# Set-up stage of the graph kernel: staging x whole in the accumulators' memory, clearing the tables in parts, and two banks for the spread inverse counts

A Trainium2 kernel in raw Bass, reviewed for correctness before it was run.

## The reference

~~~python
import numpy as np
import jax
import jax.numpy as jnp
def _softmax(x, axis=-1):
    return jax.nn.softmax(x, axis=axis)
def _gelu(x):
    return jax.nn.gelu(x, approximate=True)
def _silu(x):
    return jax.nn.silu(x)
def _sigmoid(x):
    return jax.nn.sigmoid(x)
def _layernorm(x, axis=-1, eps=1e-05):
    m = jnp.mean(x, axis=axis, keepdims=True)
    v = jnp.var(x, axis=axis, keepdims=True)
    return (x - m) / jnp.sqrt(v + eps)
def _scatter_add(tgt, idx, src, axis=0):
    return tgt.at[idx].add(src)
def _segment_sum(src, seg, n):
    return jax.ops.segment_sum(src, seg, n)
kernel_name = 'mk_gnn_resnorm_d2_gnn_r8_0943e0'
def setup_inputs(seed: int=0):
    np.random.seed(seed)
    _w = jnp.asarray
    def _rec_inputs():
        import jax
        import jax.numpy as jnp
        _gk = jax.random.key(seed)
        x = -0.000202 + 1 * jax.random.normal(jax.random.fold_in(_gk, 1), (12500, 64), jnp.float32)
        src = jax.random.randint(jax.random.fold_in(_gk, 2), (200000,), 0, 12500, jnp.int32)
        dst = jax.random.randint(jax.random.fold_in(_gk, 3), (200000,), 0, 12500, jnp.int32)
        _o = jnp.argsort(dst, stable=True)
        src = src[_o]
        dst = dst[_o]
        edge_attr_32 = 0.000155561 + 1.00019 * jax.random.normal(jax.random.fold_in(_gk, 12), (200000, 32), jnp.float32)
        return (x, src, dst, edge_attr_32)
    x, src, dst, edge_attr_32 = _rec_inputs()
    def _L0_gnn_setup():
        import jax, jax.numpy as jnp
        import numpy as np
        N_NODES = 12500
        N_EDGES = 150000
        N_FEAT = 64
        N_EDGE_FEAT = 32
        HIDDENS = 128
        N_TARGETS = 64
        def _glorot(key, fan_in, fan_out):
            lim = 1.0 / np.sqrt(fan_in)
            return jax.random.uniform(key, (fan_in, fan_out), jnp.float32, -lim, lim)
        def _mlp(h, W1, b1, W2, b2):
            h = jax.nn.leaky_relu(h @ W1 + b1, negative_slope=0.01)
            return h @ W2 + b2
        key = jax.random.key(seed)
        ks = jax.random.split(key, 20)
        inp = {'x': jax.random.normal(ks[0], (N_NODES, N_FEAT), jnp.float32), 'edge_index': jax.random.randint(ks[1], (2, N_EDGES), 0, N_NODES, jnp.int32), 'edge_attr': jax.random.normal(ks[2], (N_EDGES, N_EDGE_FEAT), jnp.float32), 'u': jax.random.normal(ks[3], (1,), jnp.float32), 'batch': jnp.zeros((N_NODES,), jnp.int32)}
        din = N_FEAT + N_EDGE_FEAT
        inp['W1f'] = _glorot(ks[4], din, HIDDENS)
        inp['b1f'] = jnp.zeros((HIDDENS,), jnp.float32)
        inp['W2f'] = _glorot(ks[5], HIDDENS, N_TARGETS)
        inp['b2f'] = jnp.zeros((N_TARGETS,), jnp.float32)
        inp['W1p'] = _glorot(ks[6], din, HIDDENS)
        inp['b1p'] = jnp.zeros((HIDDENS,), jnp.float32)
        inp['W2p'] = _glorot(ks[7], HIDDENS, N_TARGETS)
        inp['b2p'] = jnp.zeros((N_TARGETS,), jnp.float32)
        inp['Wc1'] = _glorot(ks[8], 2 * N_TARGETS, HIDDENS)
        inp['bc1'] = jnp.zeros((HIDDENS,), jnp.float32)
        inp['Wc2'] = _glorot(ks[9], HIDDENS, N_TARGETS)
        inp['bc2'] = jnp.zeros((N_TARGETS,), jnp.float32)
        return inp
    _L0_gnn_all = _L0_gnn_setup()
    _L0_gnn_in = {k: v for k, v in _L0_gnn_all.items() if k in ('u', 'W1f', 'b1f', 'W2f', 'b2f', 'W1p', 'b1p', 'W2p', 'b2p', 'Wc1', 'bc1', 'Wc2', 'bc2')}
    del _L0_gnn_all
    def _L1_gnn_setup():
        import jax, jax.numpy as jnp
        import numpy as np
        N_NODES = 12500
        N_EDGES = 200000
        IN_DIM = 64
        HID = 64
        EPS = 1e-12
        def _sage_layer(x, src, dst, deg_inv, Wl, bl, Wr):
            n = x.shape[0]
            agg = jax.ops.segment_sum(x[src], dst, num_segments=n) * deg_inv
            h = agg @ Wl.T + bl + x @ Wr.T
            norm = jnp.maximum(jnp.linalg.norm(h, axis=-1, keepdims=True), EPS)
            return jax.nn.relu(h / norm)
        key = jax.random.key(seed)
        ks = jax.random.split(key, 8)
        x = jax.random.normal(ks[0], (N_NODES, IN_DIM), dtype=jnp.float32)
        edge_index = jax.random.randint(ks[1], (2, N_EDGES), 0, N_NODES, dtype=jnp.int64)
        s = 1.0 / np.sqrt(IN_DIM)
        Wl0 = jax.random.uniform(ks[2], (HID, IN_DIM), jnp.float32, -s, s)
        bl0 = jnp.zeros((HID,), jnp.float32)
        Wr0 = jax.random.uniform(ks[3], (HID, IN_DIM), jnp.float32, -s, s)
        sh = 1.0 / np.sqrt(HID)
        Wl1 = jax.random.uniform(ks[4], (HID, HID), jnp.float32, -sh, sh)
        bl1 = jnp.zeros((HID,), jnp.float32)
        Wr1 = jax.random.uniform(ks[5], (HID, HID), jnp.float32, -sh, sh)
        return {'x': x, 'edge_index': edge_index, 'Wl0': Wl0, 'bl0': bl0, 'Wr0': Wr0, 'Wl1': Wl1, 'bl1': bl1, 'Wr1': Wr1}
    _L1_gnn_all = _L1_gnn_setup()
    _L1_gnn_in = {k: v for k, v in _L1_gnn_all.items() if k in ('Wl0', 'bl0', 'Wr0', 'Wl1', 'bl1', 'Wr1')}
    del _L1_gnn_all
    return {'x': x, 'src': src, 'dst': dst, 'edge_attr_32': edge_attr_32, 'L0_gnn_u': _L0_gnn_in['u'], 'L0_gnn_W1f': _L0_gnn_in['W1f'], 'L0_gnn_b1f': _L0_gnn_in['b1f'], 'L0_gnn_W2f': _L0_gnn_in['W2f'], 'L0_gnn_b2f': _L0_gnn_in['b2f'], 'L0_gnn_W1p': _L0_gnn_in['W1p'], 'L0_gnn_b1p': _L0_gnn_in['b1p'], 'L0_gnn_W2p': _L0_gnn_in['W2p'], 'L0_gnn_b2p': _L0_gnn_in['b2p'], 'L0_gnn_Wc1': _L0_gnn_in['Wc1'], 'L0_gnn_bc1': _L0_gnn_in['bc1'], 'L0_gnn_Wc2': _L0_gnn_in['Wc2'], 'L0_gnn_bc2': _L0_gnn_in['bc2'], 'L1_gnn_Wl0': _L1_gnn_in['Wl0'], 'L1_gnn_bl0': _L1_gnn_in['bl0'], 'L1_gnn_Wr0': _L1_gnn_in['Wr0'], 'L1_gnn_Wl1': _L1_gnn_in['Wl1'], 'L1_gnn_bl1': _L1_gnn_in['bl1'], 'L1_gnn_Wr1': _L1_gnn_in['Wr1']}
def reference(x, src, dst, edge_attr_32, L0_gnn_u, L0_gnn_W1f, L0_gnn_b1f, L0_gnn_W2f, L0_gnn_b2f, L0_gnn_W1p, L0_gnn_b1p, L0_gnn_W2p, L0_gnn_b2p, L0_gnn_Wc1, L0_gnn_bc1, L0_gnn_Wc2, L0_gnn_bc2, L1_gnn_Wl0, L1_gnn_bl0, L1_gnn_Wr0, L1_gnn_Wl1, L1_gnn_bl1, L1_gnn_Wr1):
    import jax
    import jax.numpy as jnp
    def _L0_gnn_ref(x, edge_index, edge_attr, u, batch, W1f, b1f, W2f, b2f, W1p, b1p, W2p, b2p, Wc1, bc1, Wc2, bc2):
        import jax, jax.numpy as jnp
        import numpy as np
        N_NODES = 12500
        N_EDGES = 150000
        N_FEAT = 64
        N_EDGE_FEAT = 32
        HIDDENS = 128
        N_TARGETS = 64
        def _glorot(key, fan_in, fan_out):
            lim = 1.0 / np.sqrt(fan_in)
            return jax.random.uniform(key, (fan_in, fan_out), jnp.float32, -lim, lim)
        def _mlp(h, W1, b1, W2, b2):
            h = jax.nn.leaky_relu(h @ W1 + b1, negative_slope=0.01)
            return h @ W2 + b2
        n_nodes = x.shape[0]
        n1, n2 = (edge_index[0], edge_index[1])
        future_in = jnp.concatenate([x[n2], edge_attr], axis=1)
        future_out = _mlp(future_in, W1f, b1f, W2f, b2f)
        future_agg = jax.ops.segment_sum(future_out, n1, num_segments=n_nodes)
        past_in = jnp.concatenate([x[n1], edge_attr], axis=1)
        past_out = _mlp(past_in, W1p, b1p, W2p, b2p)
        past_sum = jax.ops.segment_sum(past_out, n2, num_segments=n_nodes)
        counts = jax.ops.segment_sum(jnp.ones((past_out.shape[0],), x.dtype), n2, num_segments=n_nodes)
        past_agg = past_sum / jnp.maximum(counts, 1.0)[:, None]
        flow = jnp.concatenate([past_agg, future_agg], axis=1)
        out = _mlp(flow, Wc1, bc1, Wc2, bc2)
        return out + x
    def _L1_gnn_ref(x, edge_index, Wl0, bl0, Wr0, Wl1, bl1, Wr1):
        import jax, jax.numpy as jnp
        import numpy as np
        N_NODES = 12500
        N_EDGES = 200000
        IN_DIM = 64
        HID = 64
        EPS = 1e-12
        def _sage_layer(x, src, dst, deg_inv, Wl, bl, Wr):
            n = x.shape[0]
            agg = jax.ops.segment_sum(x[src], dst, num_segments=n) * deg_inv
            h = agg @ Wl.T + bl + x @ Wr.T
            norm = jnp.maximum(jnp.linalg.norm(h, axis=-1, keepdims=True), EPS)
            return jax.nn.relu(h / norm)
        src, dst = (edge_index[0], edge_index[1])
        deg = jax.ops.segment_sum(jnp.ones((src.shape[0],), x.dtype), dst, num_segments=x.shape[0])
        deg_inv = (1.0 / jnp.maximum(deg, 1.0))[:, None]
        h = _sage_layer(x, src, dst, deg_inv, Wl0, bl0, Wr0)
        h = _sage_layer(h, src, dst, deg_inv, Wl1, bl1, Wr1)
        return h
    edge_index = jnp.stack([src, dst])
    batch0 = jnp.zeros((12500,), jnp.int32)
    x = _layernorm(x + _L0_gnn_ref(x, edge_index, edge_attr_32, L0_gnn_u, batch0, L0_gnn_W1f, L0_gnn_b1f, L0_gnn_W2f, L0_gnn_b2f, L0_gnn_W1p, L0_gnn_b1p, L0_gnn_W2p, L0_gnn_b2p, L0_gnn_Wc1, L0_gnn_bc1, L0_gnn_Wc2, L0_gnn_bc2), axis=-1)
    x = _layernorm(x + _L1_gnn_ref(x, edge_index, L1_gnn_Wl0, L1_gnn_bl0, L1_gnn_Wr0, L1_gnn_Wl1, L1_gnn_bl1, L1_gnn_Wr1), axis=-1)
    return x
_drawn_inputs = setup_inputs
def setup_inputs(seed=0):
    import zlib
    import numpy as np
    out = dict(_drawn_inputs(seed))
    spreads = {'L0_gnn_b1f': (0.0, 0.1),
     'L0_gnn_b2f': (0.0, 0.1),
     'L0_gnn_b1p': (0.0, 0.8),
     'L0_gnn_b2p': (0.0, 0.8),
     'L0_gnn_bc1': (0.0, 0.358),
     'L0_gnn_bc2': (0.0, 0.1),
     'L1_gnn_bl0': (0.0, 0.8),
     'L1_gnn_bl1': (0.0, 0.1)}
    factors = {'L0_gnn_W1p': 8.0, 'L0_gnn_W2p': 3.815, 'L1_gnn_Wl0': 4.344}
    for name, (base, spread) in spreads.items():
        noise = np.random.default_rng([zlib.crc32(name.encode()), seed]).standard_normal(out[name].shape)
        drawn = base * np.exp(spread * noise) if base else spread * noise
        out[name] = jnp.asarray(drawn.astype(out[name].dtype))
    for name, factor in factors.items():
        out[name] = (out[name] * factor).astype(out[name].dtype)
    return out
~~~

## The kernel before

This version passed the check below.

Parts that the change does not touch are left out, as marked.

~~~python
from contextlib import ExitStack
import concourse.bass as bass
from concourse import mybir
F32 = mybir.dt.float32
I32 = mybir.dt.int32
ALU = mybir.AluOpType
ACT = mybir.ActivationFunctionType
AX_X = mybir.AxisListType.X
P = 128
N = 12500
E = 200000
D = 64
DE = 32
H = 128
TILES = 4
GROUP = TILES * P
GROUPS = -(-E // GROUP)
LAST = E - GROUP
OVERLAP = (GROUPS - 1) * GROUP - LAST
PAIRS = (GROUPS - 1) // 2
W = 64
NW = N + W
CH = 500
CP, CQ = 125, 4
CHUNKS = N // CH
NB = 3
ROWS = 12800
ZCOLS = ROWS * D // P
XFIRST = 6
LOADS = [98, 98, 98, GROUPS - 3 * 98]
EPS_LN = 1e-5
EPS_NORM = 1e-12
SLOPE = 0.01
def build(nc, x, src, dst, ea, W1f, b1f, W2f, b2f, W1p, b1p, W2p, b2p, Wc1, bc1, Wc2, bc2,
          Wl0, bl0, Wr0, Wl1, bl1, Wr1, out):
    future = [nc.dram_tensor(f"future{q}", [ROWS, D], F32).ap() for q in range(TILES)]
    xT = nc.dram_tensor("xT", [D, NW], F32).ap()
    x1 = nc.dram_tensor("x1", [N, D], F32).ap()
    h1 = nc.dram_tensor("h1", [N, D], F32).ap()
    ctx = ExitStack()
    with ctx:
        def sb(name, shape, dt=F32):
            return ctx.enter_context(nc.sbuf_tensor(name, shape, dt))
        stage = [ExitStack()]
        def tmp(name, shape, dt=F32):
            return stage[0].enter_context(nc.sbuf_tensor(name, shape, dt))
        stage_sems = []
        def tsem(name):
            stage_sems.append(stage[0].enter_context(nc.semaphore(name)))
# ... lines 50 to 60 left out
        def ps(name, shape):
            return ctx.enter_context(nc.psum_tensor(name, shape, F32))
        def sem(name):
            return ctx.enter_context(nc.semaphore(name))
        bank = [ps(f"bank{i}", [P, 512]) for i in range(8)]
        acc = sb("acc", [P, NW])
        cnt = sb("cnt", [D, NW])
        ident = sb("ident", [P, P])
        mean = sb("mean", [D, D])
        triu = sb("triu", [P, P])
        ones = sb("ones", [P, D])
        window = sb("window", [P, W])
        window_i = sb("window_i", [P, W], I32)
        dump = sb("dump", [P, 1])
        dump_i = sb("dump_i", [P, 1], I32)
        eps = sb("eps", [P, 1])
        w1px = sb("w1px", [D + 1, H])
        w1fx = sb("w1fx", [D, H])
        w1pe = sb("w1pe", [W + DE, H])
        w2f = sb("w2f", [H, D])
        w2p = sb("w2p", [H, D])
        b2frow = sb("b2frow", [P, D])
        b2pcol = sb("b2pcol", [D, 1])
        wc1 = sb("wc1", [2 * D, H])
        bc1col = sb("bc1col", [H, 1])
        wc2 = sb("wc2", [H, D])
        bc2col = sb("bc2col", [D, 1])
        wc2c = sb("wc2c", [H, D])
        xc = sb("xc", [D + 1, D])
        wlr = sb("wlr", [D, 2, 2 * D])
        wlrT = sb("wlrT", [2 * D, 2, D])
        blrow = sb("blrow", [CP, 2, D])
        inv = sb("inv", [CP, CHUNKS, CQ])
        src_i = sb("src_i", [P, GROUPS + 1, TILES], I32)
        rel0 = sb("rel0", [P, GROUPS, TILES])
# ... lines 96 to 100 left out
        rounds_i = sb("rounds_i", [1, 1], I32)
        s_const = sem("s_const")
        s_weights = sem("s_weights")
        s_iota = sem("s_iota")
        def row(v):
            return v.rearrange("(a n) -> a n", a=1)
        def col1(v):
            return v.rearrange("(n a) -> n a", a=1)
        WEIGHTS = [
            (w1px[0:D, :], W1p[0:D, :]), (w1px[D:D + 1, :], row(b1p)), (w1fx[:, :], W1f[0:D, :]),
            (w1pe[W:W + DE, :], W1p[D:D + DE, :]), (w2f[:, :], W2f), (w2p[:, :], W2p),
            (b2frow[:, :], row(b2f).to_broadcast([P, D])), (b2pcol[:, :], col1(b2p)),
            (wc1[:, :], Wc1), (bc1col[:, :], col1(bc1)), (wc2[:, :], Wc2), (bc2col[:, :], col1(bc2)),
            (wlr[:, 0, 0:D], Wl0), (wlr[:, 0, D:2 * D], Wr0), (wlr[:, 1, 0:D], Wl1), (wlr[:, 1, D:2 * D], Wr1),
            (blrow[:, 0, :], row(bl0).to_broadcast([CP, D])), (blrow[:, 1, :], row(bl1).to_broadcast([CP, D])),
        ]
        def natural(t):
            return t.rearrange("k (p q) -> k q p", q=CQ)
        def slots(t):
            return t.rearrange("k (q p) -> k q p", q=CQ)
        src_g = tmp("src_g", [98, 4, GROUP], I32)
        dst_g = tmp("dst_g", [98, 4, GROUP], I32)
        src_f = src_g[:, :, :].bitcast(F32)
        dst_f = dst_g[:, :, :].bitcast(F32)
        low = tmp("low", [98, 4])
        high = tmp("high", [98, 4])
        span = tmp("span", [98, 4])
        spans = tmp("spans", [1, GROUPS])
        widest = tmp("widest", [1, 1])
        widest_i = tmp("widest_i", [1, 1], I32)
        more_i = tmp("more_i", [1, 1], I32)
        lastrows = LOADS[3]
        parts = [(0, 98, 0, 3), (0, lastrows, 3, 4)]
        zero = tmp("zero", [P, ZCOLS // 2])
        xin = tmp("xin", [CP, NB, CQ * D])
        chunkT = tmp("chunkT", [D, NB, CH])
        centre = tmp("centre", [D, D])
        wc2T = tmp("wc2T", [D, H])
        x_c = x.rearrange("(c p q) d -> c p (q d)", p=CP, q=CQ)
        (s_float, s_ext, s_rel, s_turn, s_turned, s_rowt, s_row, s_clear, s_centre, s_wt, s_wtc, s_wc,
         sA_zero, sA_t, sA_T) = [tsem(f"set{i}") for i in range(15)]
        sA_zeroed = sem("sA_zeroed")
        s_idx = [tsem(f"s_idx{i}") for i in range(2)]
        sA_x = [tsem(f"sA_x{b}") for b in range(NB)]
        sA_xT = [sem(f"sA_xT{b}") for b in range(NB)]
        with nc.Block() as block:
            @block.sync
            def _(sp):
                def load_x(c):
                    if c >= NB:
                        sp.wait_ge(sA_t, c - NB + 1)
                    sp.dma_start(xin[:, c % NB, :], x_c[c]).then_inc(sA_x[c % NB], 16)
                def store_x(c):
                    sp.wait_ge(sA_T, c + 1)
                    sp.dma_start(xT[:, c * CH:(c + 1) * CH], chunkT[:, c % NB, :]).then_inc(sA_xT[c % NB], 16)
                for c in range(NB):
                    load_x(c)
                for t in range(CHUNKS + 1):
                    if NB <= t + 2 < CHUNKS:
                        load_x(t + 2)
                    if t >= 1:
                        store_x(t - 1)
                    if t < len(WEIGHTS):
                        to, frm = WEIGHTS[t]
                        sp.dma_start(to, frm).then_inc(s_weights, 16)
                for b in range(NB):
                    sp.wait_ge(sA_xT[b], 16 * len(range(b, CHUNKS, NB)))
            @block.gpsimd
            def _(pool):
                nc.gpsimd.memset(ident[:, :], 0.0).then_inc(s_iota, 1)
                nc.gpsimd.memset(triu[:, :], 1.0).then_inc(s_iota, 1)
                nc.gpsimd.memset(ones[:, :], 1.0).then_inc(s_const, 1)
                nc.gpsimd.memset(mean[:, :], 1.0 / D).then_inc(s_const, 1)
                nc.gpsimd.memset(eps[:, :], EPS_LN).then_inc(s_const, 1)
                nc.gpsimd.iota(window_i[:, :], pattern=[[1, W]], base=0, channel_multiplier=0).then_inc(s_iota, 1)
                nc.gpsimd.iota(dump_i[:, :], pattern=[[0, 1]], base=N, channel_multiplier=1).then_inc(s_iota, 1)
                pool.wait_ge(s_iota, 4)
                nc.gpsimd.affine_select(out=ident[:, :], in_=ident[:, :], compare_op=ALU.not_equal, fill=1.0,
                                        base=0, pattern=[[-1, P]], channel_multiplier=1).then_inc(s_const, 1)
                nc.gpsimd.memset(zero[:, :], 0.0).then_inc(sA_zero, 1)
                nc.gpsimd.affine_select(out=triu[:, :], in_=triu[:, :], compare_op=ALU.is_ge, fill=0.0,
                                        base=0, pattern=[[1, P]], channel_multiplier=-1).then_inc(s_const, 1)
                nc.gpsimd.tensor_copy(window[:, :], window_i[:, :]).then_inc(s_const, 1)
                nc.gpsimd.tensor_copy(dump[:, :], dump_i[:, :]).then_inc(s_const, 1)
                pool.wait_ge(sA_zero, 1)
                for q in range(TILES):
                    half = future[q].rearrange("(h p r) d -> h p (r d)", h=2, p=P)
                    for h in range(2):
                        pool.dma_start(half[h], zero[:, :]).then_inc(sA_zeroed, 16)
                pool.dma_start(xT[:, N:NW], zero[0:D, 0:W]).then_inc(sA_zeroed, 16)
                nc.gpsimd.memset(acc[:, :], 0.0).then_inc(s_clear, 1)
                nc.gpsimd.memset(cnt[:, :], 0.0).then_inc(s_clear, 1)
                pool.wait_ge(sA_zeroed, 16 * (2 * TILES + 1))
            @block.scalar
            def _(act):
                for k, (a, to) in enumerate(((dst, dst_g), (src, src_g))):
                    g0 = 0
                    for c, size in enumerate(LOADS):
                        full = size - (c == 3)
                        act.dma_start(to[0:full, c, :], a[g0 * GROUP:(g0 + full) * GROUP].rearrange(
                            "(g e) -> g e", e=GROUP)).then_inc(s_idx[k], 16)
                        g0 += size
                    act.dma_start(to[lastrows - 1:lastrows, 3, :],
                                  a[LAST:E].rearrange("(g e) -> g e", e=GROUP)).then_inc(s_idx[k], 16)
                for c in range(CHUNKS):
                    if c >= NB:
                        act.wait_ge(sA_xT[c % NB], 16 * (c // NB))
                    act.wait_ge(sA_t, c + 1)
                    act.copy(natural(chunkT[:, c % NB, :]), slots(bank[c % 2][0:D, 0:CH])).then_inc(sA_T, 1)
            @block.tensor
            def _(pe):
                def turn_x(c):
                    pe.wait_ge(sA_x[c % NB], 16 * (c // NB + 1))
                    if c >= 2:
                        pe.wait_ge(sA_T, c - 1)
                    for q in range(CQ):
                        last = pe.transpose(bank[c % 2][0:D, q * CP:(q + 1) * CP],
                                            xin[:, c % NB, q * D:(q + 1) * D], ident[0:CP, 0:CP])
                    last.then_inc(sA_t, 1)
                def turn_indices(k, frm, c):
                    size = LOADS[c]
                    if k >= 2:
                        pe.wait_ge(s_turned, k - 1)
                    v = frm[0:size, c, :].rearrange("g (p q) -> g q p", q=TILES)
                    for q in range(TILES):
                        last = pe.transpose(bank[2 + k % 2][:, q * size:(q + 1) * size], v[:, q, :],
                                            ident[0:size, 0:size])
                    last.then_inc(s_turn, 1)
                pe.wait_ge(s_const, 7)
                for c in range(XFIRST):
# ... lines 231 to 237 left out
                for c, size in enumerate(LOADS):
                    pe.transpose(bank[4][0:1, g0:g0 + size], low[0:size, c:c + 1], ident[0:size, 0:size])
                    last = pe.transpose(bank[5][0:1, g0:g0 + size], span[0:size, c:c + 1], ident[0:size, 0:size])
                    g0 += size
                last.then_inc(s_rowt, 1)
                for c in range(XFIRST + 8, CHUNKS):
                    turn_x(c)
                pe.wait_ge(s_weights, 16 * len(WEIGHTS))
                for k in range(4):
                    pe.transpose(bank[6][0:D, k * D:(k + 1) * D], wlr[:, k // 2, (k % 2) * D:(k % 2 + 1) * D],
                                 ident[0:D, 0:D])
                pe.transpose(bank[6][0:D, 2 * H:3 * H], wc2[:, :], ident[:, :]).then_inc(s_wt, 1)
                pe.wait_ge(s_wtc, 1)
                pe.wait_ge(s_centre, 1)
                pe.matmul(bank[7][:, 0:D], wc2T[:, :], centre[:, :], start=True, stop=True)
                pe.matmul(bank[7][0:1, D:2 * D], bc2col[:, :], centre[:, :], start=True, stop=True).then_inc(s_wc, 1)
            @block.vector
            def _(dve):
# ... lines 256 to 273 left out
                dve.wait_ge(s_const, 7)
                dve.tensor_tensor(centre[:, :], ident[0:D, 0:D], mean[:, :], ALU.subtract).then_inc(s_centre, 1)
                dve.wait_ge(s_centre, 1)
                dve.tensor_scalar(xc[0:D, :], centre[:, :], 2.0, None, ALU.mult)
                k = 0
                g0 = 0
                for c, size in enumerate(LOADS):
                    for to in (rel0, src_i):
                        dve.wait_ge(s_turn, k + 1)
                        t = bank[2 + k % 2][:, 0:TILES * size].rearrange("p (q g) -> p q g", q=TILES)
                        dve.tensor_copy(to[:, g0:g0 + size, :].rearrange("p g q -> p q g"), t).then_inc(s_turned, 1)
                        k += 1
                    g0 += size
# ... lines 287 to 289 left out
                dve.wait_ge(s_rowt, 1)
                dve.tensor_copy(base0[:, :], bank[4][0:1, 0:GROUPS]).then_inc(s_turned, 1)
                dve.tensor_copy(spans[:, :], bank[5][0:1, 0:GROUPS]).then_inc(s_row, 1)
                dve.wait_ge(s_row, 1)
                dve.tensor_reduce(widest[:, :], spans[:, :], AX_X, ALU.max).then_inc(s_row, 1)
# ... lines 295 to 299 left out
                dve.tensor_scalar(rounds_i[:, :], more_i[:, :], 1, None, ALU.add).then_inc(s_row, 1)
                dve.wait_ge(s_turned, 10)
                dve.tensor_copy(rel[:, :, :], rel0[:, :, :])
                dve.tensor_copy(base[:, :], base0[:, :])
                dve.wait_ge(s_wt, 1)
                dve.tensor_copy(wc2T[:, :], bank[6][0:D, 2 * H:3 * H]).then_inc(s_wtc, 1)
                turned = bank[6][0:D, 0:4 * D].rearrange("p (l a d) -> p l a d", l=2, a=2)
                dve.tensor_copy(wlrT[0:D, :, :], turned[:, :, 0, :])
                dve.tensor_copy(wlrT[D:2 * D, :, :], turned[:, :, 1, :])
                dve.wait_ge(s_wc, 1)
                dve.tensor_copy(wc2c[:, :], bank[7][:, 0:D])
                dve.tensor_copy(xc[D:D + 1, :], bank[7][0:1, D:2 * D])
        next_stage()
        rounds = nc.values_load(rounds_i[0:1, 0:1], min_val=1, max_val=N // W + 1)
        srcm = tmp("srcm", [P, GROUPS, TILES])
        inwin = tmp("inwin", [P, GROUPS, TILES])
        comb = tmp("comb", [P, 2, TILES, W + DE])
        xwin = tmp("xwin", [D, 2, W])
        wwin = tmp("wwin", [W + DE + 1, 2, H])
        gbuf = tmp("gbuf", [P, 2, TILES, D])
        srcT = tmp("srcT", [D + 1, 2, GROUP])
        skey = tmp("skey", [P, 2, TILES])
        equal = tmp("equal", [P, 2, TILES, P])
        later = tmp("later", [P, 2, TILES])
        away = tmp("away", [P, 2, TILES])
# ... lines 325 to 330 left out
        hidp = tmp("hidp", [P, 2, GROUP])
        psR, psT, psF, psP, psM, psD, psS, psX = bank
        psW = psD[0:W, TILES * D:TILES * D + H]
        edge_sems = []
        def esem(name):
            edge_sems.append(stage[0].enter_context(nc.semaphore(name)))
# ... lines 337 to 340 left out
        s_win = [esem(f"s_win{b}") for b in range(2)]
        s_gat = [sem(f"s_gat{b}") for b in range(2)]
        s_sc = [sem(f"s_sc{q}") for q in range(TILES)]
        gathered = [16 * TILES * (PAIRS + 1), 16 * TILES * PAIRS]
        added = 16 * GROUPS
# ... lines 346 to 383 left out
        def final(g):
            return isinstance(g, int) and g == GROUPS - 1
        def windows(dve, done):
            dve.tensor_scalar(base_i[:, :], base[:, :], float(N), None, ALU.min).then_inc(done, 1)
# ... lines 388 to 391 left out
        ea_last = ea[LAST:E, :].rearrange("(p q) f -> p q f", q=TILES)
        window_b = window[:, :].unsqueeze(1).to_broadcast([P, TILES, W])
        with nc.Fori(0, rounds) as r:
            with nc.Block() as block:
                @block.sync
                def _(sp):
# ... lines 398 to 401 left out
                    def step(g, pair, b, early):
                        if not early:
                            sp.wait_ge(s_T, g - 1)
                        sp.dma_start(comb[:, b, :, W:W + DE], ea_last if final(g) else ea_main[g]).then_inc(s_ea[b], 16)
                        at = sp.value_load(base_i[0:1, g:g + 1] if isinstance(g, int)
                                            else base_i[0:1, bass.DynSlice(g, 1)], min_val=0, max_val=N)
                        if not early:
                            sp.wait_ge(s_W, g - 1)
                        sp.sem_inc(s_sp_open, 1)
                        sp.dma_start(xwin[:, b, :], xT[:, bass.DynSlice(at, W)]).then_inc(s_win[b], 16)
                    over_groups(sp, step)
                @block.gpsimd
                def _(pool):
                    def gathers(b):
                        for q in range(TILES):
                            pool.indirect_dma_start(
                                out=gbuf[:, b, q, :], out_offset=None, in_=x[:, :],
                                in_offset=bass.IndirectOffsetOnAxis(ap=gidx[:, b, q:q + 1], axis=0)).then_inc(s_gat[b], 16)
                    def scatters(g, b):
                        if not (isinstance(g, int) and g == 0):
                            for q in range(TILES):
                                pool.wait_ge(s_sc[q], r * added + 16 * g)
                        pool.wait_ge(s_sidx, g + 1)
                        pool.wait_ge(s_sb, g + 1)
                        pool.sem_inc(s_scdone, 1)
                        for q in range(TILES):
                            pool.indirect_dma_start(
                                out=future[q][:, :],
                                out_offset=bass.IndirectOffsetOnAxis(ap=sidx[:, b, q:q + 1], axis=0),
                                in_=sbuf[:, b, q, :], in_offset=None, compute_op=ALU.add).then_inc(s_sc[q], 16)
                    pool.memset(featT[W + DE:W + DE + 1, :, :], 1.0).then_inc(s_ones, 1)
                    pool.memset(srcT[D:D + 1, :, :], 1.0).then_inc(s_ones, 1)
                    pool.wait_ge(s_gidx, 1)
                    gathers(0)
                    def step(g, pair, b, early):
                        if not final(g):
                            if not (isinstance(g, int) and g == 0):
                                pool.wait_ge(s_X, g)
                            pool.wait_ge(s_gidx, g + 2)
                            pool.sem_inc(s_open, 1)
                            gathers(1 - b)
                        if not (isinstance(g, int) and g == 0):
                            scatters(g - 1, 1 - b)
                    over_groups(pool, step)
# ... lines 446 to 449 left out
                def _(dve):
# ... lines 451 to 463 left out
                    def col(t, g):
                        return t[:, g, :] if isinstance(g, int) else t[:, bass.DynSlice(g, 1), :].rearrange("p a q -> p (a q)")
                    def add_sums(g):
                        at = dve.value_load(base_i[0:1, g:g + 1] if isinstance(g, int)
# ... lines 468 to 496 left out
                    def step(g, pair, b, early):
# ... lines 498 to 515 left out
                        dve.wait_ge(s_pslope, g + 1)
                        dve.tensor_tensor(hidp[:, b, :], hidp[:, b, :], psP[:, :], ALU.max).then_inc(s_hp, 1)
                    over_groups(dve, step)
                    messages(GROUPS - 1, 0)
# ... lines 520 to 522 left out
                def _(act):
                    def summed(g, b):
                        if not (isinstance(g, int) and g < 2):
                            act.wait_ge(s_scdone, g)
                        act.wait_ge(s_D, g + 1)
                        act.copy(sbuf[:, b, :, :], psD[:, 0:TILES * D].rearrange("p (q d) -> p q d", q=TILES)).then_inc(s_sb, 1)
                    def step(g, pair, b, early):
                        if not early:
                            act.wait_ge(s_P, g - 1)
                        act.wait_ge(s_T, g + 1)
                        act.copy(featT[0:W + DE, b, :], psT[0:W + DE, :]).then_inc(s_stk, 1)
                        act.wait_ge(s_W, g + 1)
                        act.copy(wwin[0:W, b, :], psW).then_inc(s_wwin, 1)
                        act.wait_ge(s_X, g + 1)
                        act.copy(srcT[0:D, b, :], psX[0:D, :]).then_inc(s_srcT, 1)
                        if not (isinstance(g, int) and g == 0):
                            summed(g - 1, 1 - b)
# ... lines 540 to 545 left out
                        act.wait_ge(s_P, g + 1)
                        act.activation(hidp[:, b, :], psP[:, :], ACT.Copy, scale=SLOPE).then_inc(s_pslope, 1)
                    over_groups(act, step)
                    summed(GROUPS - 1, 0)
                @block.tensor
                def _(pe):
# ... lines 552 to 583 left out
                    def step(g, pair, b, early):
# ... lines 585 to 626 left out
                        for q in range(TILES):
                            tile = slice(q * P, (q + 1) * P)
                            pe.matmul(psP[:, tile], featT[W:W + DE, b, tile], w1pe[W:W + DE, :], start=True, stop=False)
                            last = pe.matmul(psP[:, tile], srcT[:, b, tile], w1px[:, :], start=False, stop=True)
                        last.then_inc(s_P, 1)
                    over_groups(pe, step)
# ... lines 633 to 637 left out
        def stages(*works):
            for t in range(CHUNKS + len(works) - 1):
                for s in reversed(range(len(works))):
                    if works[s] and 0 <= t - s < CHUNKS:
                        works[s](t - s)
        def buffers(where, *shapes):
# ... lines 644 to 646 left out
        out_c = out.rearrange("(c p q) d -> c p (q d)", p=CP, q=CQ)
        future_c = [f[0:N, :].rearrange("(c p q) d -> c p (q d)", p=CP, q=CQ) for f in future]
        def chunk(t, c):
            return t[:, c * CH:(c + 1) * CH]
        def stored(sems, c, each=1):
            return sems[c % NB], 16 * each * (c // NB)
        def all_stored(eng, sems, each=1):
            for b in range(NB):
                eng.wait_ge(sems[b], 16 * each * len(range(b, CHUNKS, NB)))
        def by_slot(t):
            return t.rearrange("p (q d) -> p q d", q=CQ)
        def per_node(t):
            return t.unsqueeze(2).to_broadcast([CP, CQ, D])
        fut = tmp("fut", [CP, NB, TILES, CQ * D])
        fsum, past, flow, hidc, xT_b, yc, sq, var, rows = buffers(
            "c", ("fsum", CP, CQ * D), ("past", D, CH), ("flow", 2 * D, CH), ("hidc", H, CH), ("xTb", D + 1, CH),
            ("yc", CP, CQ * D), ("sq", CP, CQ * D), ("var", CP, CQ), ("rows", CP, CQ * D))
        (c_ones, c_s1, c_s2, c_sum, c_P, c_C, c_past, c_max, c_inv, c_I, c_flow, c_F, c_fT, c_H, c_hb, c_hc, c_O, c_yc,
         c_sq, c_var, c_sd, c_rs, c_rows, c_T, c_x1T, c_spread) = [tsem(f"c_{i}") for i in range(26)]
        c_fut = [tsem(f"c_fut{b}") for b in range(NB)]
        c_xT = [tsem(f"c_xT{b}") for b in range(NB)]
        c_st = [tsem(f"c_st{b}") for b in range(NB)]
        psP, psFu, psH, psO, psTr, psC, psI = bank[0:7]
        with nc.Block() as block:
            @block.sync
            def _(sp):
                def load_futures(c):
                    if c >= NB:
                        sp.wait_ge(c_sum, c - NB + 1)
                    for k in range(TILES):
                        sp.dma_start(fut[:, c % NB, k, :], future_c[k][c]).then_inc(c_fut[c % NB], 16)
                def load_x(c):
                    if c >= NB:
                        sp.wait_ge(c_O, c - NB + 1)
                    sp.dma_start(xT_b[0:D, c % NB, :], xT[:, c * CH:(c + 1) * CH]).then_inc(c_xT[c % NB], 16)
                def store_rows(c):
                    sp.wait_ge(c_rows, c + 1)
                    sp.dma_start(x1_c[c], rows[:, c % NB, :]).then_inc(c_st[c % NB], 16)
                stages(load_futures, None, load_x, None, None, None, None, store_rows)
                all_stored(sp, c_st)
            @block.gpsimd
            def _(pool):
                def sum_tables(c):
# ... lines 690 to 698 left out
                def clear_sums(c):
                    pool.wait_ge(c_P, c + 1)
                    pool.memset(chunk(acc[0:D, :], c), 0.0)
                pool.memset(acc[0:D, N:NW], 0.0)
                pool.tensor_copy(rel[:, :, :], rel0[:, :, :])
                pool.tensor_copy(base[:, :], base0[:, :])
                stages(None, sum_tables, None, clear_sums)
            @block.vector
            def _(dve):
                dve.memset(xT_b[D:D + 1, :, :], 1.0).then_inc(c_ones, 1)
                def past_side(c):
# ... lines 710 to 712 left out
                    dve.wait_ge(c_P, c + 1)
                    dve.scalar_tensor_tensor(out=past[:, b, :], in0=chunk(cnt, c), scalar=b2pcol[:, 0:1],
                                             in1=psP[0:D, 0:CH], op0=ALU.mult, op1=ALU.add).then_inc(c_past, 1)
                    dve.wait_ge(c_C, c + 1)
                    dve.tensor_scalar(inv[:, c, :], psC[0:CP, 0:CQ], 1.0, None, ALU.max).then_inc(c_max, 1)
                    dve.wait_ge(c_max, c + 1)
                    dve.reciprocal(inv[:, c, :], inv[:, c, :]).then_inc(c_inv, 1)
                def past_mean(c):
                    b = c % NB
                    if c >= NB:
                        dve.wait_ge(c_H, c - NB + 1)
                    dve.wait_ge(c_past, c + 1)
                    dve.wait_ge(c_I, c + 1)
                    dve.tensor_tensor(natural(flow[0:D, b, :]), natural(past[:, b, :]), slots(psI[0:D, 0:CH]),
                                      ALU.mult).then_inc(c_flow, 1)
                def leaky(c):
                    b = c % NB
                    dve.wait_ge(c_hb, c + 1)
                    dve.scalar_tensor_tensor(out=hidc[:, b, :], in0=hidc[:, b, :], scalar=SLOPE, in1=hidc[:, b, :],
                                             op0=ALU.mult, op1=ALU.max).then_inc(c_hc, 1)
                def variance(c):
                    b = c % NB
                    if c >= NB:
                        dve.wait_ge(c_rs, c - NB + 1)
                    dve.wait_ge(c_sq, c + 1)
                    dve.tensor_reduce(var[:, b, :], by_slot(sq[:, b, :]), AX_X, ALU.add).then_inc(c_var, 1)
# ... lines 739 to 750 left out
            def _(act):
                def future_side(c):
                    if c >= NB:
                        act.wait_ge(c_H, c - NB + 1)
                    act.wait_ge(c_F, c + 1)
                    act.copy(natural(flow[D:2 * D, c % NB, :]), slots(psFu[0:D, 0:CH])).then_inc(c_fT, 1)
                def hidden(c):
                    if c >= NB:
                        act.wait_ge(c_O, c - NB + 1)
                    act.wait_ge(c_H, c + 1)
                    act.activation(hidc[:, c % NB, :], psH[:, 0:CH], ACT.Identity, bias=bc1col[:, 0:1]).then_inc(c_hb, 1)
                def centred(c):
                    b = c % NB
# ... lines 764 to 766 left out
                    act.wait_ge(c_O, c + 1)
                    act.activation(sq[:, b, :], psO[0:CP, 0:CQ * D], ACT.Square).then_inc(c_sq, 1)
                    act.copy(yc[:, b, :], psO[0:CP, 0:CQ * D]).then_inc(c_yc, 1)
                def deviation(c):
                    b = c % NB
                    act.wait_ge(c_var, c + 1)
                    act.activation(var[:, b, :], var[:, b, :], ACT.Sqrt, bias=eps[0:CP, 0:1], scale=1.0 / D).then_inc(c_sd, 1)
                def turned(c):
                    act.wait_ge(c_T, c + 1)
                    act.copy(natural(chunk(acc[D:2 * D, :], c)), slots(psTr[0:D, 0:CH])).then_inc(c_x1T, 1)
                def keep_inverse(c):
                    act.wait_ge(c_past, c + 1)
                    act.wait_ge(c_C, c + 1)
                    act.wait_ge(c_I, c + 1)
                    act.wait_ge(c_flow, c + 1)
                    act.copy(natural(chunk(cnt, c)), slots(psI[0:D, 0:CH])).then_inc(c_spread, 1)
                def spread(c):
                    keep_inverse(c)
                    hidden(c)
                stages(None, None, future_side, spread, centred, deviation, None, turned)
            @block.tensor
            def _(pe):
                pe.wait_ge(c_ones, 1)
                def past_side(c):
                    if c >= 1:
                        pe.wait_ge(c_past, c)
                    pe.matmul(psP[0:D, 0:CH], w2p[:, :], chunk(acc, c), start=True, stop=True).then_inc(c_P, 1)
                    if c >= 1:
                        pe.wait_ge(c_max, c)
                    v = natural(chunk(cnt[0:1, :], c))
                    for q in range(CQ):
                        last = pe.transpose(psC[0:CP, q:q + 1], v[:, q, :], ident[0:1, 0:1])
                    last.then_inc(c_C, 1)
                def spread_inverse(c):
                    pe.wait_ge(c_inv, c + 1)
                    if c >= 1:
                        pe.wait_ge(c_spread, c)
                    for q in range(CQ):
                        last = pe.transpose(psI[0:D, q * CP:(q + 1) * CP], inv[:, c, q:q + 1].to_broadcast([CP, D]),
                                            ident[0:CP, 0:CP])
                    last.then_inc(c_I, 1)
                    pe.wait_ge(c_sum, c + 1)
                    if c >= 1:
                        pe.wait_ge(c_fT, c)
                    for q in range(CQ):
                        last = pe.transpose(psFu[0:D, q * CP:(q + 1) * CP], fsum[:, c % NB, q * D:(q + 1) * D],
                                            ident[0:CP, 0:CP])
                    last.then_inc(c_F, 1)
                def hidden(c):
                    pe.wait_ge(c_flow, c + 1)
                    pe.wait_ge(c_fT, c + 1)
                    if c >= 1:
                        pe.wait_ge(c_hb, c)
                    pe.matmul(psH[:, 0:CH], wc1[:, :], flow[:, c % NB, :], start=True, stop=True).then_inc(c_H, 1)
                def centred(c):
                    b = c % NB
# ... lines 823 to 826 left out
                    for q in range(CQ):
                        o = psO[0:CP, q * D:(q + 1) * D]
                        pe.matmul(o, natural(hidc[:, b, :])[:, q, :], wc2c[:, :], start=True, stop=False)
                        last = pe.matmul(o, natural(xT_b[:, b, :])[:, q, :], xc[:, :], start=False, stop=True)
                    last.then_inc(c_O, 1)
                def turn_back(c):
# ... lines 833 to 835 left out
                    for q in range(CQ):
                        last = pe.transpose(psTr[0:D, q * CP:(q + 1) * CP], rows[:, c % NB, q * D:(q + 1) * D],
                                            ident[0:CP, 0:CP])
                    last.then_inc(c_T, 1)
                stages(None, past_side, spread_inverse, hidden, centred, None, None, turn_back)
        next_stage()
        for layer in range(2):
            oneh = tmp(f"oneh{layer}", [P, 2, TILES, W])
            gb1 = tmp(f"gb{layer}", [P, 2, TILES, D])
            frm = (x1, h1)[layer]
            L = f"L{layer}_"
            edge_sems.clear()
# ... lines 848 to 856 left out
            with nc.Fori(0, rounds) as r:
                with nc.Block() as block:
# ... lines 859 to 871 left out
                    def _(dve):
# ... lines 873 to 876 left out
                        def add_sums(g, b):
# ... lines 878 to 882 left out
                            v = acc[0:D, bass.DynSlice(at, W)]
                            dve.tensor_tensor(v, v, bank[b][0:D, 0:W], ALU.add).then_inc(t_acc, 1)
                        def step(g, pair, b, early):
                            if not early:
# ... lines 887 to 923 left out
            with nc.Block() as block:
# ... lines 925 to 971 left out
                def _(dve):
                    def scale(c):
                        v = chunk(acc[0:D, :], c)
                        dve.tensor_tensor(v, v, chunk(cnt, c), ALU.mult).then_inc(u_scaled, 1)
                    def combine(c):
                        b = c % NB
# ... lines 978 to 1028 left out
                def _(act):
# ... lines 1030 to 1039 left out
                    def turned(c):
                        act.wait_ge(u_T, c + 1)
                        act.copy(natural(chunk(acc[D:2 * D, :], c)), slots(psTr[c % 2][0:D, 0:CH])).then_inc(u_hT, 1)
                    def square_y(c):
                        b = c % NB
# ... lines 1045 to 1080 left out
_INS = ['x', 'src', 'dst', 'edge_attr_32', 'L0_gnn_W1f', 'L0_gnn_b1f', 'L0_gnn_W2f', 'L0_gnn_b2f',
        'L0_gnn_W1p', 'L0_gnn_b1p', 'L0_gnn_W2p', 'L0_gnn_b2p', 'L0_gnn_Wc1', 'L0_gnn_bc1', 'L0_gnn_Wc2', 'L0_gnn_bc2',
        'L1_gnn_Wl0', 'L1_gnn_bl0', 'L1_gnn_Wr0', 'L1_gnn_Wl1', 'L1_gnn_bl1', 'L1_gnn_Wr1']
_OUTS = [((N, D), 'float32')]
def kernel(**inputs):
# ... lines 1086 to 1091 left out
    for name in _INS:
        a = _np.ascontiguousarray(inputs[name])
        arrays[f"in_{name}_dram"] = a
        args.append(nc.dram_tensor(f"in_{name}_dram", a.shape, _mybir.dt.from_np(a.dtype), kind="ExternalInput").ap())
    for i, (shape, dtype) in enumerate(_OUTS):
        dt = _mybir.dt.from_np(_np.dtype(dtype))
        args.append(nc.dram_tensor(f"out_{i}_dram", shape, dt, kind="ExternalOutput").ap())
# ... lines 1099 to 1102 left out
~~~

## The change

The set-up stage should load x in five large DMAs and store its transpose in five more, instead of moving 25 small chunks each way. It borrows `acc` for x and `cnt` for the transpose, then clears both, with GpSimd and VectorE sharing the clear of `acc`. The future tables are cleared from a smaller permanent zero tile, and the first scatter waits for that clear. In the node stage the transposed inverse counts alternate between two PSUM banks, so TensorE can run one chunk further ahead.

~~~diff
--- before.py
+++ after.py
@@ -24,9 +24,13 @@
 CP, CQ = 125, 4
 CHUNKS = N // CH
 NB = 3
 ROWS = 12800
-ZCOLS = ROWS * D // P
+PARTS = 4
+ZCOLS = ROWS * D // P // PARTS
+XPARTS = 5
+XC = CHUNKS // XPARTS
+HALF = NW // 2
 XFIRST = 6
 LOADS = [98, 98, 98, GROUPS - 3 * 98]
 EPS_LN = 1e-5
 EPS_NORM = 1e-12
@@ -73,8 +77,9 @@
         window_i = sb("window_i", [P, W], I32)
         dump = sb("dump", [P, 1])
         dump_i = sb("dump_i", [P, 1], I32)
         eps = sb("eps", [P, 1])
+        zero = sb("zero", [P, ZCOLS])
         w1px = sb("w1px", [D + 1, H])
         w1fx = sb("w1fx", [D, H])
         w1pe = sb("w1pe", [W + DE, H])
         w2f = sb("w2f", [H, D])
@@ -130,42 +135,32 @@
         widest_i = tmp("widest_i", [1, 1], I32)
         more_i = tmp("more_i", [1, 1], I32)
         lastrows = LOADS[3]
         parts = [(0, 98, 0, 3), (0, lastrows, 3, 4)]
-        zero = tmp("zero", [P, ZCOLS // 2])
-        xin = tmp("xin", [CP, NB, CQ * D])
-        chunkT = tmp("chunkT", [D, NB, CH])
+        x_all = acc[0:CP, 0:CHUNKS * CQ * D].rearrange("p (c k) -> p c k", c=CHUNKS)
+        xT_all = cnt
         centre = tmp("centre", [D, D])
         wc2T = tmp("wc2T", [D, H])
-        x_c = x.rearrange("(c p q) d -> c p (q d)", p=CP, q=CQ)
+        x_p = x.rearrange("(c p q) d -> p c (q d)", p=CP, q=CQ)
         (s_float, s_ext, s_rel, s_turn, s_turned, s_rowt, s_row, s_clear, s_centre, s_wt, s_wtc, s_wc,
          sA_zero, sA_t, sA_T) = [tsem(f"set{i}") for i in range(15)]
         sA_zeroed = sem("sA_zeroed")
+        sA_pad = sem("sA_pad")
         s_idx = [tsem(f"s_idx{i}") for i in range(2)]
-        sA_x = [tsem(f"sA_x{b}") for b in range(NB)]
-        sA_xT = [sem(f"sA_xT{b}") for b in range(NB)]
+        sA_x = [tsem(f"sA_x{i}") for i in range(XPARTS)]
+        sA_xT = [tsem(f"sA_xT{i}") for i in range(XPARTS)]
         with nc.Block() as block:
             @block.sync
             def _(sp):
-                def load_x(c):
-                    if c >= NB:
-                        sp.wait_ge(sA_t, c - NB + 1)
-                    sp.dma_start(xin[:, c % NB, :], x_c[c]).then_inc(sA_x[c % NB], 16)
-                def store_x(c):
-                    sp.wait_ge(sA_T, c + 1)
-                    sp.dma_start(xT[:, c * CH:(c + 1) * CH], chunkT[:, c % NB, :]).then_inc(sA_xT[c % NB], 16)
-                for c in range(NB):
-                    load_x(c)
-                for t in range(CHUNKS + 1):
-                    if NB <= t + 2 < CHUNKS:
-                        load_x(t + 2)
-                    if t >= 1:
-                        store_x(t - 1)
-                    if t < len(WEIGHTS):
-                        to, frm = WEIGHTS[t]
-                        sp.dma_start(to, frm).then_inc(s_weights, 16)
-                for b in range(NB):
-                    sp.wait_ge(sA_xT[b], 16 * len(range(b, CHUNKS, NB)))
+                for i in range(XPARTS):
+                    own = slice(i * XC, (i + 1) * XC)
+                    sp.dma_start(x_all[:, own, :], x_p[:, own, :]).then_inc(sA_x[i], 16)
+                for to, frm in WEIGHTS:
+                    sp.dma_start(to, frm).then_inc(s_weights, 16)
+                for i in range(XPARTS):
+                    own = slice(i * XC * CH, (i + 1) * XC * CH)
+                    sp.wait_ge(sA_T, (i + 1) * XC)
+                    sp.dma_start(xT[:, own], xT_all[:, own]).then_inc(sA_xT[i], 16)
             @block.gpsimd
             def _(pool):
                 nc.gpsimd.memset(ident[:, :], 0.0).then_inc(s_iota, 1)
                 nc.gpsimd.memset(triu[:, :], 1.0).then_inc(s_iota, 1)
@@ -181,17 +176,27 @@
                 nc.gpsimd.affine_select(out=triu[:, :], in_=triu[:, :], compare_op=ALU.is_ge, fill=0.0,
                                         base=0, pattern=[[1, P]], channel_multiplier=-1).then_inc(s_const, 1)
                 nc.gpsimd.tensor_copy(window[:, :], window_i[:, :]).then_inc(s_const, 1)
                 nc.gpsimd.tensor_copy(dump[:, :], dump_i[:, :]).then_inc(s_const, 1)
+                def clear_table(q):
+                    part = future[q].rearrange("(h p r) d -> h p (r d)", h=PARTS, p=P)
+                    for h in range(PARTS):
+                        pool.dma_start(part[h], zero[:, :]).then_inc(sA_zeroed, 16)
                 pool.wait_ge(sA_zero, 1)
-                for q in range(TILES):
-                    half = future[q].rearrange("(h p r) d -> h p (r d)", h=2, p=P)
-                    for h in range(2):
-                        pool.dma_start(half[h], zero[:, :]).then_inc(sA_zeroed, 16)
-                pool.dma_start(xT[:, N:NW], zero[0:D, 0:W]).then_inc(sA_zeroed, 16)
-                nc.gpsimd.memset(acc[:, :], 0.0).then_inc(s_clear, 1)
-                nc.gpsimd.memset(cnt[:, :], 0.0).then_inc(s_clear, 1)
-                pool.wait_ge(sA_zeroed, 16 * (2 * TILES + 1))
+                pool.dma_start(xT[:, N:NW], zero[0:D, 0:W]).then_inc(sA_pad, 16)
+                for i in range(XPARTS):
+                    pool.wait_ge(sA_x[i], 16)
+                for q in range(TILES // 2):
+                    clear_table(q)
+                pool.wait_ge(sA_t, CHUNKS)
+                pool.memset(acc[:, 0:HALF], 0.0).then_inc(s_clear, 1)
+                for i in range(XPARTS):
+                    pool.wait_ge(sA_xT[i], 16)
+                    pool.memset(cnt[:, i * XC * CH:(i + 1) * XC * CH], 0.0).then_inc(s_clear, 1)
+                pool.memset(cnt[:, N:NW], 0.0).then_inc(s_clear, 1)
+                for q in range(TILES // 2, TILES):
+                    clear_table(q)
+                pool.wait_ge(sA_pad, 16)
             @block.scalar
             def _(act):
                 for k, (a, to) in enumerate(((dst, dst_g), (src, src_g))):
                     g0 = 0
@@ -202,21 +207,19 @@
                         g0 += size
                     act.dma_start(to[lastrows - 1:lastrows, 3, :],
                                   a[LAST:E].rearrange("(g e) -> g e", e=GROUP)).then_inc(s_idx[k], 16)
                 for c in range(CHUNKS):
-                    if c >= NB:
-                        act.wait_ge(sA_xT[c % NB], 16 * (c // NB))
                     act.wait_ge(sA_t, c + 1)
-                    act.copy(natural(chunkT[:, c % NB, :]), slots(bank[c % 2][0:D, 0:CH])).then_inc(sA_T, 1)
+                    act.copy(natural(xT_all[:, c * CH:(c + 1) * CH]), slots(bank[c % 2][0:D, 0:CH])).then_inc(sA_T, 1)
             @block.tensor
             def _(pe):
                 def turn_x(c):
-                    pe.wait_ge(sA_x[c % NB], 16 * (c // NB + 1))
+                    pe.wait_ge(sA_x[c // XC], 16)
                     if c >= 2:
                         pe.wait_ge(sA_T, c - 1)
                     for q in range(CQ):
                         last = pe.transpose(bank[c % 2][0:D, q * CP:(q + 1) * CP],
-                                            xin[:, c % NB, q * D:(q + 1) * D], ident[0:CP, 0:CP])
+                                            x_all[:, c, q * D:(q + 1) * D], ident[0:CP, 0:CP])
                     last.then_inc(sA_t, 1)
                 def turn_indices(k, frm, c):
                     size = LOADS[c]
                     if k >= 2:
@@ -308,8 +311,10 @@
                 dve.tensor_copy(wlrT[D:2 * D, :, :], turned[:, :, 1, :])
                 dve.wait_ge(s_wc, 1)
                 dve.tensor_copy(wc2c[:, :], bank[7][:, 0:D])
                 dve.tensor_copy(xc[D:D + 1, :], bank[7][0:1, D:2 * D])
+                dve.wait_ge(sA_t, CHUNKS)
+                dve.memset(acc[:, HALF:NW], 0.0)
         next_stage()
         rounds = nc.values_load(rounds_i[0:1, 0:1], min_val=1, max_val=N // W + 1)
         srcm = tmp("srcm", [P, GROUPS, TILES])
         inwin = tmp("inwin", [P, GROUPS, TILES])
@@ -417,8 +422,10 @@
                             pool.indirect_dma_start(
                                 out=gbuf[:, b, q, :], out_offset=None, in_=x[:, :],
                                 in_offset=bass.IndirectOffsetOnAxis(ap=gidx[:, b, q:q + 1], axis=0)).then_inc(s_gat[b], 16)
                     def scatters(g, b):
+                        if isinstance(g, int) and g == 0:
+                            pool.wait_ge(sA_zeroed, 16 * PARTS * TILES)
                         if not (isinstance(g, int) and g == 0):
                             for q in range(TILES):
                                 pool.wait_ge(s_sc[q], r * added + 16 * g)
                         pool.wait_ge(s_sidx, g + 1)
@@ -665,9 +672,10 @@
          c_sq, c_var, c_sd, c_rs, c_rows, c_T, c_x1T, c_spread) = [tsem(f"c_{i}") for i in range(26)]
         c_fut = [tsem(f"c_fut{b}") for b in range(NB)]
         c_xT = [tsem(f"c_xT{b}") for b in range(NB)]
         c_st = [tsem(f"c_st{b}") for b in range(NB)]
-        psP, psFu, psH, psO, psTr, psC, psI = bank[0:7]
+        psP, psFu, psH, psO, psTr, psC = bank[0:6]
+        psI = bank[6:8]
         with nc.Block() as block:
             @block.sync
             def _(sp):
                 def load_futures(c):
@@ -722,9 +730,9 @@
                     if c >= NB:
                         dve.wait_ge(c_H, c - NB + 1)
                     dve.wait_ge(c_past, c + 1)
                     dve.wait_ge(c_I, c + 1)
-                    dve.tensor_tensor(natural(flow[0:D, b, :]), natural(past[:, b, :]), slots(psI[0:D, 0:CH]),
+                    dve.tensor_tensor(natural(flow[0:D, b, :]), natural(past[:, b, :]), slots(psI[c % 2][0:D, 0:CH]),
                                       ALU.mult).then_inc(c_flow, 1)
                 def leaky(c):
                     b = c % NB
                     dve.wait_ge(c_hb, c + 1)
@@ -778,9 +786,9 @@
                     act.wait_ge(c_past, c + 1)
                     act.wait_ge(c_C, c + 1)
                     act.wait_ge(c_I, c + 1)
                     act.wait_ge(c_flow, c + 1)
-                    act.copy(natural(chunk(cnt, c)), slots(psI[0:D, 0:CH])).then_inc(c_spread, 1)
+                    act.copy(natural(chunk(cnt, c)), slots(psI[c % 2][0:D, 0:CH])).then_inc(c_spread, 1)
                 def spread(c):
                     keep_inverse(c)
                     hidden(c)
                 stages(None, None, future_side, spread, centred, deviation, None, turned)
@@ -798,12 +806,12 @@
                         last = pe.transpose(psC[0:CP, q:q + 1], v[:, q, :], ident[0:1, 0:1])
                     last.then_inc(c_C, 1)
                 def spread_inverse(c):
                     pe.wait_ge(c_inv, c + 1)
-                    if c >= 1:
-                        pe.wait_ge(c_spread, c)
+                    if c >= 2:
+                        pe.wait_ge(c_spread, c - 1)
                     for q in range(CQ):
-                        last = pe.transpose(psI[0:D, q * CP:(q + 1) * CP], inv[:, c, q:q + 1].to_broadcast([CP, D]),
+                        last = pe.transpose(psI[c % 2][0:D, q * CP:(q + 1) * CP], inv[:, c, q:q + 1].to_broadcast([CP, D]),
                                             ident[0:CP, 0:CP])
                     last.then_inc(c_I, 1)
                     pe.wait_ge(c_sum, c + 1)
                     if c >= 1:
~~~

## The check

The check is the build for the chip, then a run in the instruction-level simulator with its race detector on. The run must end, and the outputs must be finite and agree with the reference within bounds. The ways it can end:

A. it passes
B. a data race: two accesses to the same memory (SBUF, PSUM or DRAM) that nothing orders, a PSUM bank conflict among them
C. a semaphore race: a wait that different increments can meet, or an increment or clear that is not ordered with a wait and can change what the wait sees
D. deadlock or hang: instructions wait on each other for ever, whether the build finds the cycle, the simulator stops, or the run times out
E. NaN or inf turns up in an output or on the way
F. wrong values: finite, but they differ from the reference by more than the check allows
G. a read of memory that was never written or still holds another tile's data, or an access out of bounds
H. the build refuses the kernel: no space, an operand or instruction that the hardware rules do not allow, or a check of the builder such as low-precision accumulation
I. the chip stops the program with an error

## The review, before the run

**`acc` as x staging.** `x_all` covers 25·256 = 6400 columns on 125 partitions. Five DMAs fill it, each on its own `sA_x[i]`, and TensorE waits `sA_x[c // XC], 16` before chunk c.

The clear splits at HALF = 6282, inside x's columns, so both halves overwrite x. GpSimd waits `sA_t, CHUNKS` before its half, and VectorE waits the same before `dve.memset(acc[:, HALF:NW], 0.0)`. `sA_t` rises once per chunk on the last transpose, so 25 means every read is done. The loads are ordered transitively through TensorE. The two memsets touch disjoint columns.

**`cnt` as transpose staging.** ScalarE writes chunk c and raises `sA_T`. Sync waits `sA_T, (i + 1) * XC` (5 to 25) before storing part i. GpSimd waits `sA_xT[i], 16` before clearing that part, and columns N:NW are cleared separately. Each chunk has its own columns, so dropping ScalarE's old wait for a free staging slot is sound. Banks 0 and 1 keep `sA_T, c - 1`.

**Stores to `xT`.** Sync no longer waits for them, but GpSimd waits for all five and for `sA_pad` before the block ends. `sA_xT` is now a stage semaphore. Its increments have all landed and been waited on before the stage changes.

**Table clears outliving the block.** **Table clears.** ROWS·D/128/4 = 1600 columns matches `zero` and r·d = 25·64. There are 4 tables × 4 parts = 16 DMAs, so `sA_zeroed` ends at 256 = `16 * PARTS * TILES`. The wait can only be met by all of them.

The source `zero` is now allocated with `sb`, so no later stage reuses its bytes. `sA_zeroed` comes from `sem`, so it is not among the stage semaphores. GpSimd issues every scatter and waits in `scatters(0)`; later scatters follow in program order, and the node stage follows those.

This relies on `scatters` receiving a Python 0. `over_groups` is not shown, but the existing `isinstance(g, int) and g == 0` test there and the `g < 2` test in `summed` imply that the first groups are peeled. If they were not, scatters would be issued without the wait on `sA_zeroed`. This place deserves the least trust.

**Deadlock in set-up.** GpSimd gives its seven `s_const` increments before its new waits. Sync issues all 18 weight DMAs before waiting on `sA_T`. ScalarE issues the index loads before its copies. VectorE's new wait comes last, after `s_wc`, when TensorE has already finished the x transposes. No cycle appears.

**Two banks for `psI`.** TensorE at chunk c waits `c_spread, c - 1`, so ScalarE has finished chunk c−2, the last user of that bank. `keep_inverse` itself waits `c_flow, c + 1`, so VectorE's read is covered too, and the two readers never meet in one bank. Bank 7 was unused in the visible node-stage code, and its edge-stage use as `psX` ends at the stage boundary.

The wait is looser by one chunk, so other buffers were checked. `inv` has a slot per chunk, `psFu` keeps `c_fT`, and `psC` keeps `c_max`. Writes to `cnt` still wait `c_past` and `c_C`.

**Space.** `zero` adds 6400 bytes per partition permanently. The permanent tiles come to about 139 KB with it, and the node stage adds about 49 KB. That is near 187 KB, below the roughly 208 KiB usable per partition that the Trainium skill's SBUF page gives. The edge stage looks slightly smaller. Some allocations are hidden.

**Shapes and reads.** The x load is a three-dimensional pattern whose later dims stay inside a partition. Every column of `x_all` and of `cnt[:, 0:N]` is written before it is read. Arithmetic is unchanged, since only the placement of data moves.

Chances: A 84, B 6, C 2, D 2, E 1, F 1, G 1, H 3, I 0.

Forecast: A

## The result

The version passed the check.

## Why

The result decides the outcome. The reasons below come from the code, since no run with a line removed is shown.

**x inside `acc`.** The five loads write `x_all`, and TensorE reads each part only after `pe.wait_ge(sA_x[c // XC], 16)`. Each part has its own semaphore, so no other load can meet that wait. Both clears come after all 25 transposes: `pool.wait_ge(sA_t, CHUNKS)` and `dve.wait_ge(sA_t, CHUNKS)`.

HALF is 12564 / 2 = 6282, and x ends at column 6400. GpSimd's half therefore covers chunks 0 to 23 and part of chunk 24, and VectorE's half starts inside chunk 24 (columns 6144 to 6399). Had GpSimd skipped its wait, its memset could have zeroed x under TensorE's reads. That slip was not run.

**The transpose inside `cnt`.** ScalarE writes each chunk once, to its own columns. Sync stores part i after `sp.wait_ge(sA_T, (i + 1) * XC)`, and GpSimd clears it after `pool.wait_ge(sA_xT[i], 16)`. Waiting on `sA_T` alone before the clear could have left the store DMA still reading. The same five waits take over from the waits that Sync used to make for `xT`, and `pool.wait_ge(sA_pad, 16)` takes over the padding columns from GpSimd's old wait on `sA_zeroed`.

**Clears that outlive the set-up block.** **The table clears.** Three things hold together here. The source moved from `tmp` to `sb`, so later tiles cannot take its bytes. `sA_zeroed` is made with `sem`, outside the stage's list. The count is 4 tables × 4 parts × 16 = 256, which equals `16 * PARTS * TILES`, so the wait in `scatters` needs every DMA.

The semaphore is neither raised nor cleared again in the code printed, so by that code the wait is met at once on later trips of the rounds loop. Leaving `zero` as a stage tile could have let edge tiles reuse its bytes. A smaller count would not have asked for every clear.

**Two banks for `psI`.** Chunk c uses `psI[c % 2]`, last used by chunk c − 2. `pe.wait_ge(c_spread, c - 1)` asks for c − 1 increments, which are chunks 0 to c − 2. ScalarE raises `c_spread` only after `act.wait_ge(c_flow, c + 1)`, so VectorE's read of that chunk is finished too. The same looser wait with one bank could have let TensorE overwrite chunk c − 1 before it was copied.

**Deadlock.** Sync issues all loads and weights before its first wait. GpSimd's new waits follow its seven `s_const` increments, which TensorE needs first. VectorE's new wait is its last.

**Not settled.** The body of `over_groups` and the end of a stage (`next_stage`) are left out. The pass, with the race detector on, is evidence that the first scatter is ordered after the clears and that VectorE's last memset, which increments no semaphore, is ordered with the next stage. The lines that peel the first groups and end the stage cannot be read. The number of rounds depends on the data, and only the checked input was run.

## On a chip

The simulator pass says nothing about how the eight table clears queued late on GpSimd fare on a chip. The Trainium skill's page on debugging hangs lists too many descriptors on the Pool queue among the causes of a hang, and whether this kernel comes near that limit was not run. Any gain in time from fewer, larger DMAs is also open.

## The review in hindsight

The forecast was right. The deciding step was to follow each borrowed or outliving memory to the last access. `acc` goes to `sA_t` at 25, each part of `cnt` to `sA_xT[i]`, and `zero` to its permanent allocation together with the count of 256. For `psI` it went beyond the changed wait and found that `keep_inverse` waits on `c_flow`, which covers the second reader of the bank.

It named the peeled first group as the place of least trust and inferred it from the `isinstance` tests. The pass agrees with that inference.

There is a real gap. VectorE's new `dve.memset(acc[:, HALF:NW], 0.0)` has no increment, and the review never says what orders it with the edge stage's use of `acc`. In the code printed, the `tensor_copy` writes just before it also end the block without an increment and passed in the earlier version. That would have lent some support to relying on stage boundaries, though the printed code first reads those two results in the node stage, one stage later than `acc`.

## What to carry to other kernels

When a buffer is lent to another use before its clear, find every reader of the lent data, DMA stores included, and check that the clear waits for the completion of each and not for the writer's alone. When DMAs are allowed to run on past a stage, check three things together: the lifetime of the source memory, the lifetime of the semaphore, and whether the final wait equals the full count. When a buffer is doubled and its wait is loosened by one, check every reader of the older slot and every other buffer that the old wait happened to protect.
